# Combine phase: shared-expert transposes and their copies moved one chunk further ahead, with load order and root buffers adapted

A Trainium2 kernel in raw Bass, reviewed for correctness before it was run.

## The reference

~~~python
import numpy as np
import jax
import jax.numpy as jnp
def _softmax(x, axis=-1):
    return jax.nn.softmax(x, axis=axis)
def _gelu(x):
    return jax.nn.gelu(x, approximate=True)
def _silu(x):
    return jax.nn.silu(x)
def _sigmoid(x):
    return jax.nn.sigmoid(x)
def _layernorm(x, axis=-1, eps=1e-05):
    m = jnp.mean(x, axis=axis, keepdims=True)
    v = jnp.var(x, axis=axis, keepdims=True)
    return (x - m) / jnp.sqrt(v + eps)
def _scatter_add(tgt, idx, src, axis=0):
    return tgt.at[idx].add(src)
def _segment_sum(src, seg, n):
    return jax.ops.segment_sum(src, seg, n)
kernel_name = 'mk_sandwich_d1_jaxref_r4_6f48b5'
def setup_inputs(seed: int=0):
    np.random.seed(seed)
    _w = jnp.asarray
    def _L0_attn_setup():
        import jax, jax.numpy as jnp
        import numpy as np
        D_MODEL, D_HIDDEN = (256, 512)
        B, L = (4, 1024)
        def _lin(x, w, b=None):
            y = jnp.einsum('bld,od->blo', x, w)
            return y if b is None else y + b
        def _depthwise_conv(x, conv_w, conv_b):
            lhs = jnp.transpose(x, (0, 2, 1))
            y = jax.lax.conv_general_dilated(lhs, conv_w, window_strides=(1,), padding=[(1, 1)], dimension_numbers=('NCH', 'OIH', 'NCH'), feature_group_count=D_MODEL)
            y = y + conv_b[None, :, None]
            return jnp.transpose(y, (0, 2, 1))
        key = jax.random.key(seed)
        ks = jax.random.split(key, 16)
        r = lambda k, shape, s: s * jax.random.normal(k, shape, dtype=jnp.float32)
        inp = {'x': r(ks[0], (B, L, D_MODEL), 1.0), 'w1': r(ks[1], (D_MODEL, D_MODEL), 0.02), 'w2': r(ks[2], (D_MODEL, D_MODEL), 0.02), 'w3': r(ks[3], (D_MODEL, D_MODEL), 0.02), 'conv_w': r(ks[4], (D_MODEL, 1, 3), 0.1), 'conv_b': r(ks[5], (D_MODEL,), 0.02), 'A_w': r(ks[6], (D_HIDDEN, D_MODEL), 0.001), 'A_b': jnp.ones((D_HIDDEN,), jnp.float32), 'B_w': r(ks[7], (D_HIDDEN, D_MODEL), 0.02), 'B_b': jnp.zeros((D_HIDDEN,), jnp.float32), 'C_w': r(ks[8], (D_MODEL, D_HIDDEN), 0.02), 'C_b': jnp.zeros((D_MODEL,), jnp.float32), 'D_w': r(ks[9], (D_MODEL, D_MODEL), 0.02), 'D_b': jnp.zeros((D_MODEL,), jnp.float32), 'dl_w': r(ks[10], (D_HIDDEN, D_MODEL), 0.001), 'dl_b': -5.0 * jnp.ones((D_HIDDEN,), jnp.float32)}
        return inp
    _L0_attn_in = _L0_attn_setup()
    def _L0_ffn_setup():
        import jax, jax.numpy as jnp
        import numpy as np
        B, S, D, F, E, K = (4, 512, 256, 1024, 8, 2)
        FS = 256
        LN_EPS = 1e-05
        def _swiglu(x, gu_w, dn_w):
            gate, up = jnp.split(x @ gu_w, 2, axis=-1)
            gate = jnp.clip(gate, -10.0, 10.0)
            return jax.nn.silu(gate) * up @ dn_w
        key = jax.random.key(seed)
        ks = jax.random.split(key, 6)
        s = 0.02
        return {'x': jax.random.normal(ks[0], (B, S, D), jnp.float32), 'ln_gamma': jnp.ones((D,), jnp.float32), 'ln_beta': jnp.zeros((D,), jnp.float32), 'router_w': jax.random.normal(ks[1], (D, E), jnp.float32) * s, 'gate_up_w': jax.random.normal(ks[2], (E, D, 2 * F), jnp.float32) * s, 'down_w': jax.random.normal(ks[3], (E, F, D), jnp.float32) * s, 'shared_gate_up_w': jax.random.normal(ks[4], (D, 2 * FS), jnp.float32) * s, 'shared_down_w': jax.random.normal(ks[5], (FS, D), jnp.float32) * s}
    _L0_ffn_in = _L0_ffn_setup()
    _d = {'L0_attn_x': _L0_attn_in['x'], 'L0_attn_w1': _L0_attn_in['w1'], 'L0_attn_w2': _L0_attn_in['w2'], 'L0_attn_w3': _L0_attn_in['w3'], 'L0_attn_conv_w': _L0_attn_in['conv_w'], 'L0_attn_conv_b': _L0_attn_in['conv_b'], 'L0_attn_A_w': _L0_attn_in['A_w'], 'L0_attn_A_b': _L0_attn_in['A_b'], 'L0_attn_B_w': _L0_attn_in['B_w'], 'L0_attn_B_b': _L0_attn_in['B_b'], 'L0_attn_C_w': _L0_attn_in['C_w'], 'L0_attn_C_b': _L0_attn_in['C_b'], 'L0_attn_D_w': _L0_attn_in['D_w'], 'L0_attn_D_b': _L0_attn_in['D_b'], 'L0_attn_dl_w': _L0_attn_in['dl_w'], 'L0_attn_dl_b': _L0_attn_in['dl_b'], 'L0_ffn_ln_gamma': _L0_ffn_in['ln_gamma'], 'L0_ffn_ln_beta': _L0_ffn_in['ln_beta'], 'L0_ffn_router_w': _L0_ffn_in['router_w'], 'L0_ffn_gate_up_w': _L0_ffn_in['gate_up_w'], 'L0_ffn_down_w': _L0_ffn_in['down_w'], 'L0_ffn_shared_gate_up_w': _L0_ffn_in['shared_gate_up_w'], 'L0_ffn_shared_down_w': _L0_ffn_in['shared_down_w']}
    _x0 = _d['L0_attn_x']
    _d['L0_attn_x'] = jax.random.normal(jax.random.fold_in(jax.random.key(seed), 1), (4, 1024, 256), dtype=_x0.dtype)
    del _x0
    return _d
def reference(L0_attn_x, L0_attn_w1, L0_attn_w2, L0_attn_w3, L0_attn_conv_w, L0_attn_conv_b, L0_attn_A_w, L0_attn_A_b, L0_attn_B_w, L0_attn_B_b, L0_attn_C_w, L0_attn_C_b, L0_attn_D_w, L0_attn_D_b, L0_attn_dl_w, L0_attn_dl_b, L0_ffn_ln_gamma, L0_ffn_ln_beta, L0_ffn_router_w, L0_ffn_gate_up_w, L0_ffn_down_w, L0_ffn_shared_gate_up_w, L0_ffn_shared_down_w):
    def _L0_attn_ref(x, w1, w2, w3, conv_w, conv_b, A_w, A_b, B_w, B_b, C_w, C_b, D_w, D_b, dl_w, dl_b):
        import jax, jax.numpy as jnp
        import numpy as np
        D_MODEL, D_HIDDEN = (256, 512)
        B, L = (4, 1024)
        def _lin(x, w, b=None):
            y = jnp.einsum('bld,od->blo', x, w)
            return y if b is None else y + b
        def _depthwise_conv(x, conv_w, conv_b):
            lhs = jnp.transpose(x, (0, 2, 1))
            y = jax.lax.conv_general_dilated(lhs, conv_w, window_strides=(1,), padding=[(1, 1)], dimension_numbers=('NCH', 'OIH', 'NCH'), feature_group_count=D_MODEL)
            y = y + conv_b[None, :, None]
            return jnp.transpose(y, (0, 2, 1))
        x = _lin(x, w1)
        x = _depthwise_conv(x, conv_w, conv_b)
        x = jax.nn.silu(x)
        x_delta = jax.nn.softplus(_lin(x, dl_w, dl_b))
        A_t = _lin(x, A_w, A_b)
        A_bar = jnp.exp(-x_delta * A_t)
        B_x = _lin(x, B_w, B_b)
        A_cum = jnp.cumprod(A_bar, axis=1)
        h = jnp.cumsum(B_x * A_cum, axis=1)
        ssm_out = _lin(h, C_w, C_b) + _lin(x, D_w, D_b)
        x_res = jax.nn.silu(_lin(ssm_out, w2))
        z = ssm_out * x_res
        out = ssm_out + _lin(z, w3)
        return out
    def _L0_ffn_ref(x, ln_gamma, ln_beta, router_w, gate_up_w, down_w, shared_gate_up_w, shared_down_w):
        import jax, jax.numpy as jnp
        import numpy as np
        B, S, D, F, E, K = (4, 512, 256, 1024, 8, 2)
        FS = 256
        LN_EPS = 1e-05
        def _swiglu(x, gu_w, dn_w):
            gate, up = jnp.split(x @ gu_w, 2, axis=-1)
            gate = jnp.clip(gate, -10.0, 10.0)
            return jax.nn.silu(gate) * up @ dn_w
        b, s, d = x.shape
        xf = x.reshape(-1, d)
        mu = jnp.mean(xf, axis=-1, keepdims=True)
        var = jnp.var(xf, axis=-1, keepdims=True)
        xn = (xf - mu) * jax.lax.rsqrt(var + LN_EPS) * ln_gamma + ln_beta
        logits = xn @ router_w
        probs = jax.nn.softmax(logits, axis=-1)
        topv, topi = jax.lax.top_k(probs, K)
        topv = topv / jnp.sum(topv, axis=-1, keepdims=True)
        comb = jnp.sum(jax.nn.one_hot(topi, E, dtype=xn.dtype) * topv[..., None], axis=1)
        out = jnp.zeros_like(xf)
        for e in range(E):
            out = out + comb[:, e:e + 1] * _swiglu(xn, gate_up_w[e], down_w[e])
        out = out + _swiglu(xn, shared_gate_up_w, shared_down_w)
        return out.reshape(b, s, d)
    x = L0_attn_x
    x = x + _layernorm(_L0_attn_ref(_layernorm(x, axis=-1), L0_attn_w1, L0_attn_w2, L0_attn_w3, L0_attn_conv_w, L0_attn_conv_b, L0_attn_A_w, L0_attn_A_b, L0_attn_B_w, L0_attn_B_b, L0_attn_C_w, L0_attn_C_b, L0_attn_D_w, L0_attn_D_b, L0_attn_dl_w, L0_attn_dl_b), axis=-1)
    x = x + _layernorm(_L0_ffn_ref(_layernorm(x, axis=-1), L0_ffn_ln_gamma, L0_ffn_ln_beta, L0_ffn_router_w, L0_ffn_gate_up_w, L0_ffn_down_w, L0_ffn_shared_gate_up_w, L0_ffn_shared_down_w), axis=-1)
    return x
_drawn_inputs = setup_inputs
def setup_inputs(seed=0):
    import zlib
    import numpy as np
    out = dict(_drawn_inputs(seed))
    spreads = {'L0_attn_A_b': (1.0, 0.2),
     'L0_attn_B_b': (0.0, 0.1),
     'L0_attn_C_b': (0.0, 0.1),
     'L0_attn_D_b': (0.0, 0.1),
     'L0_attn_dl_b': (-5.0, 0.2),
     'L0_ffn_ln_gamma': (1.0, 0.2),
     'L0_ffn_ln_beta': (0.0, 0.1)}
    factors = {'L0_attn_A_w': 52.368, 'L0_attn_D_w': 4.325, 'L0_attn_dl_w': 55.353}
    for name, (base, spread) in spreads.items():
        noise = np.random.default_rng([zlib.crc32(name.encode()), seed]).standard_normal(out[name].shape)
        drawn = base * np.exp(spread * noise) if base else spread * noise
        out[name] = jnp.asarray(drawn.astype(out[name].dtype))
    for name, factor in factors.items():
        out[name] = (out[name] * factor).astype(out[name].dtype)
    return out
~~~

## The kernel before

This version passed the check below.

Parts that the change does not touch are left out, as marked.

~~~python
import concourse.bass as bass
from concourse import mybir
from contextlib import ExitStack
F32 = mybir.dt.float32
F32R = mybir.dt.float32r
I32 = mybir.dt.int32
ALU = mybir.AluOpType
ACT = mybir.ActivationFunctionType
AX = mybir.AxisListType
P = 128
B, L, D, H = 4, 1024, 256, 512
E, F, FS, K = 8, 1024, 256, 2
T = B * L
DC, HC, FC, SC = D // P, H // P, F // P, FS // P
HALF = 512
HT = HALF // P
LT = L // P
TT = T // P
EPS = 1e-5
CLIP = 10.0
EXP_CAP = 1e9
W1_AT, DL_AT, A_AT, B_AT = 0, DC * D, DC * (D + H), DC * (D + 2 * H)
C_AT = DC * (D + 3 * H)
DD_AT = C_AT + HC * D
W2_AT, W3_AT = DD_AT + DC * D, DD_AT + 2 * DC * D
RT_AT = W3_AT + DC * D
W_COLS = RT_AT + DC * E
SGU_AT, SDN_AT = 0, DC * 2 * FS
S_COLS = SDN_AT + SC * D
V_CW, V_CB = 0, 3 * DC
V_AB = V_CB + DC
V_BB, V_DLB = V_AB + HC, V_AB + 2 * HC
V_CDB = V_DLB + HC
V_G, V_BE = V_CDB + 2 * DC, V_CDB + 3 * DC
V_COLS = V_BE + DC
def split_weights(nc, weights, consts, w_hi, w_lo, vec, ident, ident_r, zeros, ones, neg_half, eps):
    with ExitStack() as ctx:
        raw = ctx.enter_context(nc.sbuf_tensor("raw_w", [P, W_COLS], F32))
        loaded = [ctx.enter_context(nc.semaphore(f"prep_loaded{i}")) for i in range(len(weights))]
        vec_loaded = ctx.enter_context(nc.semaphore("vec_loaded"))
        hi_ready = ctx.enter_context(nc.semaphore("prep_hi"))
        lo_ready = ctx.enter_context(nc.semaphore("prep_lo"))
        made = ctx.enter_context(nc.semaphore("consts_made"))
# ... lines 44 to 76 left out
        def _(pool):
            nc.gpsimd.memset(ident[:, :], 0.0).then_inc(made, 1)
            pool.wait_ge(made, 1)
            nc.gpsimd.affine_select(out=ident[:, :], in_=ident[:, :], compare_op=ALU.not_equal, fill=1.0,
                                    base=0, pattern=[[-1, P]], channel_multiplier=1).then_inc(made, 2)
def mixer(nc, x, xs_dram, x1_dram, n_dram, pick, val, slot_f, fill, w_hi, w_lo, vec, ident, ident_r, zeros, ones, neg_half, eps):
    with ExitStack() as ctx:
        def sb(name, shape, dt=F32):
            return ctx.enter_context(nc.sbuf_tensor(name, shape, dt))
        def sem(name):
            return ctx.enter_context(nc.semaphore(name))
# ... lines 88 to 141 left out
        banks = [ctx.enter_context(nc.psum_tensor(f"bank{i}", [P, HALF], F32)) for i in range(8)]
# ... lines 143 to 168 left out
        LINKS = 20 + 2 * K
        UNITS = [(half, j) for half in range(2) for j in range(HC)]
        NU = len(UNITS)
        HH = ((h_hi, h_lo), (xt_hi[:, :, :].rearrange("p c (a l) -> p (c a) l", l=HALF),
                             xt_lo[:, :, :].rearrange("p c (a l) -> p (c a) l", l=HALF)))
        S_BANKS = ((6, 7), (4, 5))
        U_BANKS = (0, 1, 2, 3)
        BESIDE_A = [([(1, 1)], []), ([], [(0, 9)]), ([], [(0, 10)]), ([], [(0, 11)]),
                    ([], [(1, 2), (1, 3)]), ([], [(1, 4), (1, 5)])]
        BESIDE_C = [[(1, 6)], [(1, 7)], [(1, 8)], [(1, 9)], [(1, 10)], [(1, 11)],
                    [(0, 1), (0, 2)], [(0, 3), (0, 4)], [(0, 5), (0, 6)], [(0, 7), (0, 8)]]
        def run(eng, a_stage, c_step, d_stage):
            def turn(b, first):
                for a in range(6):
                    if not first:
# ... lines 184 to 231 left out
        def _(pe):
# ... lines 233 to 286 left out
            def d_stage(k, half, d):
# ... lines 288 to 313 left out
                if d == 4:
                    pe.wait_ge(g_ready, 2 * k + 2)
                    pe.wait_ge(z_lo_ready, k + 1)
                    for t in range(HT):
# ... lines 318 to 320 left out
                        for c in range(DC):
                            w3 = slice(W3_AT + c * D, W3_AT + (c + 1) * D)
                            product_t(out, z_hi[:, c, toks], z_lo[:, c, toks], w_hi[:, w3], w_lo[:, w3], c == 0, False)
                        for c in range(DC):
                            part = banks[6 + t // 2][:, at + c * P:at + (c + 1) * P]
                            nc.tensor.matmul(part, s_out_hi[:, c, toks], ident_r[:, :], start=False, stop=False)
                            i = nc.tensor.matmul(part, s_out_lo[:, c, toks], ident_r[:, :], start=False, stop=c == DC - 1)
                        i.then_inc(w3_done, 1)
                if d == 7:
# ... lines 330 to 347 left out
                if d == 10:
                    pe.wait_ge(counted, k + 1)
                    if isinstance(k, int) and k == 0:
                        pe.wait_ge(before_made, 1)
                    nc.tensor.matmul(banks[6][:, 0:E], before[:, :], count[:, :], start=True, stop=True)
                    nc.tensor.matmul(banks[6][:, E:2 * E], ones[:, 0:P], count[:, :], start=True, stop=True).then_inc(counts_done, 1)
            run(pe, a_stage, c_step, d_stage)
        @block.scalar
# ... lines 356 to 434 left out
        def _(dve):
# ... lines 436 to 444 left out
            def a_stage(b, a):
                if a == 0:
                    dve.wait_ge(x_loaded, b * 16 + 16)
                    moments(lambda t: x_in[:, t, :], st, mv, LT, a_order, b * 3 + 1, mv_ready)
                    dve.wait_ge(mv_ready, b + 1)
                    dve.wait_ge(rs_ready, b + 1)
                    for t in range(LT):
                        i = nc.vector.tensor_scalar(x_in[:, t, :], x_in[:, t, :], mv[:, t, 0:1], rs[:, t:t + 1],
                                                    ALU.subtract, ALU.mult)
                    i.then_inc(xn_ready, 1)
# ... lines 455 to 615 left out
            run(dve, a_stage, c_step, d_stage)
        @block.gpsimd
        def _(pool):
            def chain(order, first, steps):
                for n, (out, x0, x1, op) in enumerate(steps):
                    i = nc.gpsimd.tensor_tensor(out, x0, x1, op)
                    if n < len(steps) - 1:
                        i.then_inc(order, 1)
                        pool.wait_ge(order, first + n + 1)
                return i
            def a_stage(b, a):
                if a == 0:
                    pool.wait_ge(mv_ready, b + 1)
                    chain(pool_a, b, [(ve[:, :], mv[:, :, 1], eps[:, 0:LT], ALU.add),
                                      (rs[:, :], ve[:, :], neg_half[:, 0:LT], ALU.pow)]).then_inc(rs_ready, 1)
            def c_step(b, n):
                if n >= 2:
                    m = n - 2
                    half, j = UNITS[m]
                    if half == 0:
                        pool.wait_ge(acum_ready, b * NU + m + 1)
                        nc.gpsimd.tensor_tensor(carry_a[:, j:j + 1], a_cum[:, HALF - 1:HALF], ones[:, 0:1],
                                                ALU.mult).then_inc(carried, 1)
                        pool.wait_ge(h_ready, b * NU + m + 1)
                        nc.gpsimd.tensor_tensor(carry_h[:, j:j + 1], h[:, m % 2, HALF - 1:HALF], ones[:, 0:1],
                                                ALU.mult).then_inc(carried, 1)
                    pool.wait_ge(h_hi_ready, b * NU + m + 1)
                    nc.gpsimd.tensor_tensor(HH[half][1][:, j, :], h[:, m % 2, :], HH[half][0][:, j, :],
                                            ALU.subtract).then_inc(h_lo_ready, 1)
            def d_stage(k, half, d):
                if d == 5:
                    pool.wait_ge(mv2_ready, k + 1)
                    chain(pool_d, k * 7, [(ve2[:, :], mv2[:, 0:HT, 1], eps[:, 0:HT], ALU.add),
                                          (rs2[:, :], ve2[:, :], neg_half[:, 0:HT], ALU.pow)]).then_inc(rs2_ready, 1)
                if d == 6:
                    var = mv2[:, HT:2 * HT, 1]
                    pool.wait_ge(mv3_ready, k + 1)
                    chain(pool_d, k * 7 + 1, [(ve3[:, :], var, eps[:, 0:HT], ALU.add),
                                              (rs3[:, :], ve3[:, :], neg_half[:, 0:HT], ALU.pow),
                                              (ve4[:, :], var, rs3[:, :], ALU.mult),
                                              (ve4[:, :], ve4[:, :], rs3[:, :], ALU.mult),
                                              (ve4[:, :], ve4[:, :], eps[:, 0:HT], ALU.add),
                                              (ve4[:, :], ve4[:, :], neg_half[:, 0:HT], ALU.pow),
                                              (rs4[:, :], ve4[:, :], rs3[:, :], ALU.mult)]).then_inc(rs4_ready, 1)
                if d == 11:
                    pool.wait_ge(slots_ready, k + 2)
                    pool.sem_inc(pool_seen, 1)
                    for t in range(HT):
                        for m in range(K):
                            nc.gpsimd.indirect_dma_start(
                                out=xs_dram, out_offset=bass.IndirectOffsetOnAxis(ap=slot_now[:, t, m:m + 1], axis=0),
                                in_=n2[:, t, :], in_offset=None).then_inc(scattered, 16)
            nc.gpsimd.memset(before[:, :], 1.0).then_inc(before_set, 1)
            pool.wait_ge(before_set, 1)
            nc.gpsimd.affine_select(out=before[:, :], in_=before[:, :], compare_op=ALU.is_gt, fill=0.0,
                                    base=0, pattern=[[1, P]], channel_multiplier=-1).then_inc(before_made, 1)
            pool.sem_inc(h_lo_ready, 2)
# ... lines 673 to 678 left out
G = 384
GT = G // P
NG = (T * K + E * (G - 1)) // G
CW = 4 * P + D
MAXG = T // G + 1
CAP = T + G
TC = 4
NC = TT // TC
def token_rows(dram):
    return dram.rearrange("b l d -> (b l) d").rearrange("(c t p) d -> c p t d", t=TC, p=P)
def plan(nc, shared, s_hi, s_lo, xs_dram, pick, val, slot_f, fill, slot, weight, group_expert, group_row, zeros):
    with ExitStack() as ctx:
        def sb(name, shape, dt=F32):
            return ctx.enter_context(nc.sbuf_tensor(name, shape, dt))
        def sem(name):
            return ctx.enter_context(nc.semaphore(name))
# ... lines 695 to 713 left out
        steps, ends_ready, ends_cleared = sem("plan_steps"), sem("ends_ready"), sem("ends_cleared")
        loaded = [sem(f"shared_loaded{i}") for i in range(len(shared))]
        s_hi_ready = sem("shared_hi")
        block = ctx.enter_context(nc.Block())
        @block.sync
        def _(sp):
            for n, (at, src, chunks) in enumerate(shared):
                sp.dma_start(raw_s[:, at:at + chunks * src.shape[1]].rearrange("p (c n) -> p c n", c=chunks),
                             src.rearrange("(c p) n -> p c n", p=P)).then_inc(loaded[n], 16)
# ... lines 723 to 729 left out
        def _(act):
            for n, (at, src, chunks) in enumerate(shared):
                cols = slice(at, at + chunks * src.shape[1])
                act.wait_ge(loaded[n], 16)
                nc.scalar.activation(s_hi[:, cols], raw_s[:, cols], ACT.Copy).then_inc(s_hi_ready, 1)
        @block.gpsimd
        def _(pool):
            for n, (at, src, chunks) in enumerate(shared):
                cols = slice(at, at + chunks * src.shape[1])
                pool.wait_ge(s_hi_ready, n + 1)
                nc.gpsimd.tensor_tensor(s_lo[:, cols], raw_s[:, cols], s_hi[:, cols], ALU.subtract)
        @block.vector
        def _(dve):
# ... lines 743 to 791 left out
def experts(nc, w_e, xs_dram, y_dram, group_expert, group_row, vec, ident):
    with ExitStack() as ctx:
        def sb(name, shape, dt=F32):
            return ctx.enter_context(nc.sbuf_tensor(name, shape, dt))
        def sem(name):
            return ctx.enter_context(nc.semaphore(name))
        RAW, RING, AHEAD, LAG = 4, FC, 5, 2
# ... lines 799 to 809 left out
        gate_ps = [ctx.enter_context(nc.psum_tensor(f"gate_ps{i}", [P, 512], F32)) for i in range(2)]
        up_ps = [ctx.enter_context(nc.psum_tensor(f"up_ps{i}", [P, 512], F32)) for i in range(2)]
        x_ps = ctx.enter_context(nc.psum_tensor("x_ps", [P, 512], F32))
        down_ps = [ctx.enter_context(nc.psum_tensor(f"down_ps{i}", [P, 512], F32)) for i in range(GT)]
# ... lines 814 to 821 left out
        block = ctx.enter_context(nc.Block())
        def groups(eng, turn):
            turn(0, 0)
            with eng.Fori(0, (NG - 1) // 2) as i:
                for k in range(2):
                    turn(i * 2 + 1 + k, 1 - k)
        assert NG % 2 == 1
        @block.sync
        def _(sp):
# ... lines 831 to 841 left out
            def expert_of(g):
                return sp.value_load(group_expert[0:1, bass.ds(g, 1)], min_val=0, max_val=E - 1)
            def turn(g, par):
                e = expert_of(g)
                for f in range(FC):
# ... lines 847 to 851 left out
            load_rows(0, 0)
            turn(0, 0)
            turn(1, 1)
            turn(2, 0)
            with sp.Fori(0, (NG - 3) // 2) as i:
                for k in range(2):
                    g = i * 2 + 3 + k
                    store_y(g - 3, 0 if k == 0 else 1)
                    turn(g, 1 - k)
            e = expert_of(NG)
            for f in range(AHEAD):
# ... lines 863 to 868 left out
        def _(pe):
            def turn_rows(g, par, c):
                if c == 0:
                    pe.wait_ge(rows_loaded[par], (g_half(g, par)) * 16 + 16)
                pe.wait_ge(x_f_ready, g * DC + c + 1)
                for t in range(GT):
                    i = nc.tensor.transpose(x_ps[:, t * P:(t + 1) * P], rows[:, par, t, c * P:(c + 1) * P], ident[:, :])
                i.then_inc(x_turned, 1)
            def gate_up(g, par, f):
# ... lines 878 to 881 left out
                for ps, at, done in ((gate_ps, 0, gate_done), (up_ps, 2 * P, up_done)):
                    out = ps[f % 2][:, 0:G]
                    for c in range(DC):
                        cols = slice(at + c * P, at + (c + 1) * P)
                        nc.tensor.matmul(out, e_hi[:, f, cols], xg_hi[:, par, c, :], start=c == 0, stop=False)
                        nc.tensor.matmul(out, e_hi[:, f, cols], xg_lo[:, par, c, :], start=False, stop=False)
                        i = nc.tensor.matmul(out, e_lo[:, f, cols], xg_hi[:, par, c, :], start=False, stop=c == DC - 1)
                    i.then_inc(done, 1)
            def down(g, f):
# ... lines 891 to 893 left out
                for t in range(GT):
                    toks = slice(t * P, (t + 1) * P)
                    out = down_ps[t][:, 0:D]
                    nc.tensor.matmul(out, hg_hi[:, f % 4, toks], e_hi[:, f, 4 * P:CW], start=f == 0, stop=False)
                    nc.tensor.matmul(out, hg_hi[:, f % 4, toks], e_lo[:, f, 4 * P:CW], start=False, stop=False)
                    i = nc.tensor.matmul(out, hg_lo[:, f % 4, toks], e_hi[:, f, 4 * P:CW], start=False, stop=f == FC - 1)
                i.then_inc(down_done, 1)
            def turn(g, par):
                for f in range(FC):
                    gate_up(g, par, f)
# ... lines 904 to 909 left out
            for c in range(DC):
                turn_rows(0, 0, c)
            groups(pe, turn)
            for f in range(FC - LAG, FC):
                down(NG - 1, f)
        @block.scalar
        def _(act):
# ... lines 917 to 920 left out
            def rows_hi(g, par, c):
                act.wait_ge(x_turned, g * DC + c + 1)
                nc.scalar.activation(xg_hi[:, par, c, :], x_ps[:, 0:G], ACT.Identity,
                                     bias=vec[:, V_BE + c:V_BE + c + 1],
                                     scale=vec[:, V_G + c:V_G + c + 1]).then_inc(x_hi_ready, 1)
            def turn(g, par):
                for f in range(FC):
                    act.wait_ge(clipped, g * FC + f + 1)
# ... lines 929 to 938 left out
            for f in range(AHEAD):
                split(0, f)
            groups(act, turn)
        @block.vector
        def _(dve):
# ... lines 944 to 950 left out
            def copy_y(g, par):
                dve.wait_ge(down_done, (g + 1) * FC + FC)
                dve.wait_ge(y_stored[par], (g_half(g, par)) * 16 + 16)
                for t in range(GT):
                    i = nc.vector.tensor_copy(y[:, par, t, :], down_ps[t][:, 0:D])
                i.then_inc(y_ready, 1)
            def turn(g, par):
                for f in range(FC):
                    if f == LAG and not (isinstance(g, int) and g == 0):
# ... lines 960 to 977 left out
            for c in range(DC):
                rows_lo(0, 0, c)
            groups(dve, turn)
            copy_y(NG - 1, 0)
        @block.gpsimd
        def _(pool):
            def split(g, f):
                pool.wait_ge(hi_ready, g * FC + f + 1)
                nc.gpsimd.tensor_tensor(e_lo[:, f, :], raw[:, f % RAW, :], e_hi[:, f, :], ALU.subtract).then_inc(lo_ready, 1)
            pool.sem_inc(lo_ready, RAW)
            for f in range(AHEAD):
                split(0, f)
            def turn(g, par):
                for f in range(FC):
                    ahead = f + AHEAD
                    split(g + ahead // FC, ahead % FC)
            groups(pool, turn)
def g_half(g, par):
    if isinstance(g, int):
        return g // 2
    return (g - par) // 2
def combine(nc, y_dram, n_dram, x1_dram, out, slot, weight, s_hi, s_lo, vec, ident, neg_half, eps):
    with ExitStack() as ctx:
        def sb(name, shape, dt=F32):
            return ctx.enter_context(nc.sbuf_tensor(name, shape, dt))
        def sem(name):
            return ctx.enter_context(nc.semaphore(name))
        x1 = sb("c_x1", [P, 2, TC, D])
        n_rows = sb("c_n", [P, 2, TC, D])
        ye = sb("c_ye", [P, 2, TC, K, D])
        acc = sb("c_acc", [P, 2, TC, D])
        nt_hi = sb("nt_hi", [P, DC, HALF], F32R)
        nt_lo = sb("nt_lo", [P, DC, HALF], F32R)
        nt_f = sb("nt_f", [P, DC, HALF])
        gate = sb("c_gate", [P, SC, HALF])
        hid_hi = sb("hid_hi", [P, SC, HALF], F32R)
        hid_lo = sb("hid_lo", [P, SC, HALF], F32R)
        st = sb("c_st", [P, TC, 6])
        mv = sb("c_mv", [P, 2, TC, 2])
        ve = sb("c_ve", [P, TC])
        rs = sb("c_rs", [P, TC])
        nt_ps, gate_ps, up_ps, down_ps = ([ctx.enter_context(nc.psum_tensor(f"{name}{i}", [P, HALF], F32)) for i in range(2)]
                                          for name in ("nt_ps", "c_gate_ps", "c_up_ps", "c_down_ps"))
        x1_loaded = [sem(f"c_x1_loaded{i}") for i in range(2)]
        n_loaded = [sem(f"c_n_loaded{i}") for i in range(2)]
        gathered = [sem(f"gathered{i}") for i in range(2)]
        stored = [sem(f"out_stored{i}") for i in range(2)]
        nt_done, nt_hi_ready, nt_f_ready, nt_lo_ready = sem("nt_done"), sem("nt_hi_ready"), sem("nt_f_ready"), sem("nt_lo_ready")
        gate_done, up_done, down_done = sem("c_gate_done"), sem("c_up_done"), sem("c_down_done")
        clipped, silu_ready, hid_ready = sem("c_clipped"), sem("c_silu"), sem("c_hid_ready")
        hid_hi_ready, hid_lo_ready = sem("c_hid_hi"), sem("c_hid_lo")
        mixed, mixed_one, order, seen = sem("c_mixed"), sem("c_mixed_one"), sem("c_order"), sem("c_seen")
        moments_ready, rs_ready, ve_ready = sem("c_moments"), sem("c_rs_ready"), sem("c_ve_ready")
        normed, out_ready = sem("c_normed"), sem("c_out_ready")
        block = ctx.enter_context(nc.Block())
        def steps(eng, turn):
            turn(0, 0, True)
            with eng.Fori(0, (NC - 2) // 2) as i:
                for k in range(2):
                    turn(i * 2 + 1 + k, 1 - k, True)
            turn(NC - 1, 1, False)
        assert NC % 2 == 0
        @block.sync
        def _(sp):
            def load_n(c, par):
                sp.dma_start(n_rows[:, par, :, :], token_rows(n_dram)[c, :, :, :]).then_inc(n_loaded[par], 16)
            def load_x1(c, par):
                sp.dma_start(x1[:, par, :, :], token_rows(x1_dram)[c, :, :, :]).then_inc(x1_loaded[par], 16)
            def store(c, par):
                sp.wait_ge(out_ready, c + 3)
                sp.dma_start(token_rows(out)[c, :, :, :], x1[:, par, :, :]).then_inc(stored[par], 16)
            for par in range(2):
                load_n(par, par)
                load_x1(par, par)
            with sp.Fori(0, (NC - 2) // 2) as i:
                for par in range(2):
                    c = i * 2 + par
                    sp.wait_ge(nt_done, c * DC + DC)
                    load_n(c + 2, par)
                    store(c, par)
                    sp.wait_ge(stored[par], i * 16 + 16)
                    load_x1(c + 2, par)
            for par in range(2):
                store(NC - 2 + par, par)
            for par in range(2):
                sp.wait_ge(stored[par], 16 * (NC // 2))
        @block.gpsimd
        def _(pool):
            def roots(c):
                pool.wait_ge(moments_ready, c + 1)
                if c >= 1:
                    pool.wait_ge(normed, c)
                nc.gpsimd.tensor_tensor(ve[:, :], mv[:, c % 2, :, 1], eps[:, 0:TC], ALU.add).then_inc(ve_ready, 1)
                pool.wait_ge(ve_ready, c + 1)
                nc.gpsimd.tensor_tensor(rs[:, :], ve[:, :], neg_half[:, 0:TC], ALU.pow).then_inc(rs_ready, 1)
            for c in range(NC):
                if c >= 2:
                    pool.wait_ge(mixed, c - 1)
                for t in range(TC):
                    for k in range(K):
                        nc.gpsimd.indirect_dma_start(
                            out=ye[:, c % 2, t, k, :], out_offset=None, in_=y_dram,
                            in_offset=bass.IndirectOffsetOnAxis(ap=slot[:, c * TC + t, k:k + 1], axis=0)
                        ).then_inc(gathered[c % 2], 16)
                if c >= 1:
                    roots(c - 1)
            roots(NC - 1)
        @block.tensor
        def _(pe):
            def turned(c, par):
                pe.wait_ge(n_loaded[par], g_half(c, par) * 16 + 16)
                pe.wait_ge(nt_hi_ready, c * DC + DC)
                pe.wait_ge(nt_f_ready, c * DC + DC)
                for f in range(DC):
                    for t in range(TC):
                        i = nc.tensor.transpose(nt_ps[f][:, t * P:(t + 1) * P], n_rows[:, par, t, f * P:(f + 1) * P],
                                                ident[:, :])
                    i.then_inc(nt_done, 1)
            def gate_up(c):
                pe.wait_ge(nt_lo_ready, c + 1)
                pe.wait_ge(hid_ready, c * SC + SC)
                for f in range(SC):
                    for ps, at, done in ((gate_ps, 0, gate_done), (up_ps, FS, up_done)):
                        for m in range(DC):
                            cols = slice(SGU_AT + m * 2 * FS + at + f * P, SGU_AT + m * 2 * FS + at + (f + 1) * P)
                            nc.tensor.matmul(ps[f][:, :], s_hi[:, cols], nt_hi[:, m, :], start=m == 0, stop=False)
                            nc.tensor.matmul(ps[f][:, :], s_hi[:, cols], nt_lo[:, m, :], start=False, stop=False)
                            i = nc.tensor.matmul(ps[f][:, :], s_lo[:, cols], nt_hi[:, m, :], start=False, stop=m == DC - 1)
                        i.then_inc(done, 1)
            def down(c):
                pe.wait_ge(mixed_one, c + 1)
                pe.wait_ge(hid_lo_ready, c + 1)
                for t in range(TC):
                    toks = slice(t * P, (t + 1) * P)
                    out_ps = down_ps[t // 2][:, (t % 2) * D:(t % 2 + 1) * D]
                    for f in range(SC):
                        cols = slice(SDN_AT + f * D, SDN_AT + (f + 1) * D)
                        nc.tensor.matmul(out_ps, hid_hi[:, f, toks], s_hi[:, cols], start=f == 0, stop=False)
                        nc.tensor.matmul(out_ps, hid_hi[:, f, toks], s_lo[:, cols], start=False, stop=False)
                        i = nc.tensor.matmul(out_ps, hid_lo[:, f, toks], s_hi[:, cols], start=False, stop=f == SC - 1)
                i.then_inc(down_done, 1)
            def turn(c, par, beside):
                if beside:
                    turned(c + 1, 1 - par)
                    gate_up(c + 1)
                    down(c + 1)
            turned(0, 0)
            gate_up(0)
            down(0)
            steps(pe, turn)
        @block.scalar
        def _(act):
            def shared(c):
                for f in range(DC):
                    act.wait_ge(nt_done, c * DC + f + 1)
                    if f == 0:
                        act.wait_ge(up_done, c * SC + SC)
                    b, g = vec[:, V_BE + f:V_BE + f + 1], vec[:, V_G + f:V_G + f + 1]
                    nc.scalar.activation(nt_hi[:, f, :], nt_ps[f][:, :], ACT.Identity, bias=b, scale=g).then_inc(nt_hi_ready, 1)
                    nc.scalar.activation(nt_f[:, f, :], nt_ps[f][:, :], ACT.Identity, bias=b, scale=g).then_inc(nt_f_ready, 1)
                for f in range(SC):
                    act.wait_ge(clipped, c * SC + f + 1)
                    nc.scalar.activation(gate[:, f, :], gate[:, f, :], ACT.Silu).then_inc(silu_ready, 1)
                act.wait_ge(down_done, c + 1)
                act.wait_ge(hid_ready, c * SC + SC + SC)
                nc.scalar.activation(hid_hi[:, :, :], gate[:, :, :], ACT.Copy).then_inc(hid_hi_ready, 1)
            def turn(c, par, beside):
                if beside:
                    shared(c + 1)
            act.sem_inc(nt_hi_ready, DC)
            act.sem_inc(nt_f_ready, DC)
            shared(0)
            steps(act, turn)
        @block.vector
        def _(dve):
            def nt_low(c):
                dve.wait_ge(nt_f_ready, c * DC + 2 * DC)
                nc.vector.tensor_tensor(nt_lo[:, :, :], nt_f[:, :, :], nt_hi[:, :, :], ALU.subtract).then_inc(nt_lo_ready, 1)
            def clip(c, f):
                dve.wait_ge(gate_done, c * SC + f + 1)
                nc.vector.tensor_scalar(gate[:, f, :], gate_ps[f][:, :], CLIP, -CLIP, ALU.min, ALU.max).then_inc(clipped, 1)
            def times_up(c, f):
                dve.wait_ge(silu_ready, c * SC + f + 1)
                dve.wait_ge(up_done, c * SC + f + 1 + SC)
                nc.vector.tensor_tensor(gate[:, f, :], up_ps[f][:, :], gate[:, f, :], ALU.mult).then_inc(hid_ready, 1)
            def hid_low(c):
                dve.wait_ge(hid_hi_ready, c + 1)
                nc.vector.tensor_tensor(hid_lo[:, :, :], gate[:, :, :], hid_hi[:, :, :], ALU.subtract).then_inc(hid_lo_ready, 1)
            def mix(c, par, m):
                if m == 0:
                    dve.wait_ge(out_ready, c + 1)
                    dve.wait_ge(down_done, c + 2)
                    dve.wait_ge(gathered[par], g_half(c, par) * 16 * TC * K + 16 * TC * K)
                for t in range(TC):
                    before = down_ps[t // 2][:, (t % 2) * D:(t % 2 + 1) * D] if m == 0 else acc[:, par, t, :]
                    j = nc.vector.scalar_tensor_tensor(out=acc[:, par, t, :], in0=ye[:, par, t, m, :],
                                                       scalar=weight[:, bass.ds(c * TC + t, 1), m:m + 1].rearrange("p t k -> p (t k)"),
                                                       in1=before, op0=ALU.mult, op1=ALU.add)
                j.then_inc(mixed_one if m == 0 else mixed, 1)
            def stats(c, par):
                dve.wait_ge(mixed, c + 1)
                for t in range(TC):
                    j = nc.vector.bn_stats(st[:, t, :], acc[:, par, t, :])
                j.then_inc(order, 1)
                dve.wait_ge(order, c + 1)
                dve.sem_inc(seen, 1)
                for t in range(TC):
                    j = nc.vector.bn_aggr(mv[:, par, t, :], st[:, t, :])
                j.then_inc(moments_ready, 1)
            def norm(c, par):
                dve.wait_ge(rs_ready, c + 1)
                for t in range(TC):
                    j = nc.vector.tensor_scalar(acc[:, par, t, :], acc[:, par, t, :], mv[:, par, t, 0:1], rs[:, t:t + 1],
                                                ALU.subtract, ALU.mult)
                j.then_inc(normed, 1)
            def finish(c, par):
                dve.wait_ge(normed, c + 1)
                dve.wait_ge(x1_loaded[par], g_half(c, par) * 16 + 16)
                nc.vector.tensor_tensor(x1[:, par, :, :], x1[:, par, :, :], acc[:, par, :, :], ALU.add).then_inc(out_ready, 1)
            def turn(c, par, beside):
                first = isinstance(c, int) and c == 0
                if beside:
                    nt_low(c + 1)
                mix(c, par, 0)
                if beside:
                    clip(c + 1, 0)
                    clip(c + 1, 1)
                dve.wait_ge(mixed_one, c + 2)
                mix(c, par, 1)
                if beside:
                    times_up(c + 1, 0)
                    times_up(c + 1, 1)
                stats(c, par)
                if beside:
                    hid_low(c + 1)
                if not first:
                    norm(c - 1, 1 - par)
                    finish(c - 1, 1 - par)
            dve.sem_inc(mixed_one, 1)
            dve.sem_inc(out_ready, 2)
            dve.sem_inc(hid_ready, SC)
            dve.sem_inc(up_done, SC)
            dve.sem_inc(down_done, 1)
            nt_low(0)
            clip(0, 0)
            clip(0, 1)
            times_up(0, 0)
            times_up(0, 1)
            hid_low(0)
            steps(dve, turn)
            norm(NC - 1, 1)
            finish(NC - 1, 1)
def program(nc, d, out):
    scratch = lambda name, shape: nc.dram_tensor(name, shape, F32, kind="Internal").ap()
    x1_dram = scratch("x1_scratch", (B, L, D))
    n_dram = scratch("n_scratch", (B, L, D))
    xs_dram = scratch("xs_scratch", (E * CAP, D))
    y_dram = scratch("y_scratch", (NG * G, D))
    with ExitStack() as ctx:
        def sb(name, shape, dt=F32):
            return ctx.enter_context(nc.sbuf_tensor(name, shape, dt))
        vec = sb("vec", [P, V_COLS])
        slot = sb("slot", [P, TT, K], I32)
        weight = sb("weight", [P, TT, K])
        group_expert = sb("group_expert", [P, NG + 1], I32)
        group_row = sb("group_row", [P, NG + 1], I32)
        s_hi, s_lo = sb("s_hi", [P, S_COLS], F32R), sb("s_lo", [P, S_COLS], F32R)
        ident = sb("ident", [P, P])
        neg_half = sb("neg_half", [P, LT])
        eps = sb("eps", [P, LT])
        with ExitStack() as first:
            def sb1(name, shape, dt=F32):
                return first.enter_context(nc.sbuf_tensor(name, shape, dt))
# ... lines 1251 to 1256 left out
            split_weights(nc, [(W1_AT, d["w1_t"], DC), (DL_AT, d["dl_w_t"], DC), (A_AT, d["A_w_t"], DC),
                               (B_AT, d["B_w_t"], DC), (C_AT, d["C_w_t"], HC), (DD_AT, d["D_w_t"], DC),
                               (W2_AT, d["w2_t"], DC), (W3_AT, d["w3_t"], DC), (RT_AT, d["router"], DC)],
                          d["vecs"], w_hi, w_lo, vec, ident, ident_r, zeros, ones, neg_half, eps)
            mixer(nc, d["x"], xs_dram, x1_dram, n_dram, pick, val, slot_f, fill, w_hi, w_lo, vec, ident, ident_r,
                  zeros, ones, neg_half, eps)
            plan(nc, [(SGU_AT, d["sgu"], DC), (SDN_AT, d["sdn"], SC)], s_hi, s_lo, xs_dram, pick, val, slot_f, fill,
                 slot, weight, group_expert, group_row, zeros)
        experts(nc, d["w_e"], xs_dram, y_dram, group_expert, group_row, vec, ident)
        combine(nc, y_dram, n_dram, x1_dram, out, slot, weight, s_hi, s_lo, vec, ident, neg_half, eps)
def kernel(**inputs):
    import numpy as np
    import concourse.bacc as bacc
    from concourse.bass_utils import run_bass_kernel_spmd as run
    a = {k.replace("L0_attn_", "").replace("L0_ffn_", "f_"): np.asarray(v) for k, v in inputs.items()}
    cols = lambda v: v.reshape(-1, P).T
# ... lines 1273 to 1280 left out
    arrays = {k: np.ascontiguousarray(v) for k, v in arrays.items()}
    nc = bacc.Bacc("TRN2", target_bir_lowering=False, num_devices=1)
    d = {k: nc.dram_tensor(k, v.shape, mybir.dt.from_np(v.dtype), kind="ExternalInput").ap() for k, v in arrays.items()}
    out = nc.dram_tensor("out", (B, L, D), F32, kind="ExternalOutput").ap()
# ... lines 1285 to 1287 left out
~~~

## The change

The combine phase handles eight chunks of four token tiles, and the shared expert of the next chunk runs beside the mixing of the current one. The change moves the transposes of the normalised rows, their high and low copies included, to two chunks ahead, so that the gate and up matmuls of the next chunk can start at the head of a turn. The sync engine now loads `n_rows` ahead of the `x1` store and reload. `ve` and `rs` get two halves, so a chunk's root no longer waits for the previous chunk's normalisation.

~~~diff
--- before.py
+++ after.py
@@ -1013,10 +1013,10 @@
         hid_hi = sb("hid_hi", [P, SC, HALF], F32R)
         hid_lo = sb("hid_lo", [P, SC, HALF], F32R)
         st = sb("c_st", [P, TC, 6])
         mv = sb("c_mv", [P, 2, TC, 2])
-        ve = sb("c_ve", [P, TC])
-        rs = sb("c_rs", [P, TC])
+        ve = sb("c_ve", [P, 2, TC])
+        rs = sb("c_rs", [P, 2, TC])
         nt_ps, gate_ps, up_ps, down_ps = ([ctx.enter_context(nc.psum_tensor(f"{name}{i}", [P, HALF], F32)) for i in range(2)]
                                           for name in ("nt_ps", "c_gate_ps", "c_up_ps", "c_down_ps"))
         x1_loaded = [sem(f"c_x1_loaded{i}") for i in range(2)]
         n_loaded = [sem(f"c_n_loaded{i}") for i in range(2)]
@@ -1030,13 +1030,15 @@
         moments_ready, rs_ready, ve_ready = sem("c_moments"), sem("c_rs_ready"), sem("c_ve_ready")
         normed, out_ready = sem("c_normed"), sem("c_out_ready")
         block = ctx.enter_context(nc.Block())
         def steps(eng, turn):
-            turn(0, 0, True)
-            with eng.Fori(0, (NC - 2) // 2) as i:
-                for k in range(2):
-                    turn(i * 2 + 1 + k, 1 - k, True)
-            turn(NC - 1, 1, False)
+            for c in range(2):
+                turn(c, c, 2)
+            with eng.Fori(1, NC // 2 - 1) as i:
+                for par in range(2):
+                    turn(i * 2 + par, par, 2)
+            for par in range(2):
+                turn(NC - 2 + par, par, 1 - par)
         assert NC % 2 == 0
         @block.sync
         def _(sp):
             def load_n(c, par):
@@ -1048,29 +1050,36 @@
                 sp.dma_start(token_rows(out)[c, :, :, :], x1[:, par, :, :]).then_inc(stored[par], 16)
             for par in range(2):
                 load_n(par, par)
                 load_x1(par, par)
-            with sp.Fori(0, (NC - 2) // 2) as i:
+            def n_next(c, par):
+                sp.wait_ge(nt_done, c * DC + DC)
+                load_n(c + 2, par)
+            def x1_next(c, par):
+                store(c, par)
+                sp.wait_ge(stored[par], g_half(c, par) * 16 + 16)
+                load_x1(c + 2, par)
+            n_next(0, 0)
+            with sp.Fori(0, (NC - 4) // 2) as i:
                 for par in range(2):
-                    c = i * 2 + par
-                    sp.wait_ge(nt_done, c * DC + DC)
-                    load_n(c + 2, par)
-                    store(c, par)
-                    sp.wait_ge(stored[par], i * 16 + 16)
-                    load_x1(c + 2, par)
+                    n_next(i * 2 + par + 1, 1 - par)
+                    x1_next(i * 2 + par, par)
+            n_next(NC - 3, 1)
+            for par in range(2):
+                x1_next(NC - 4 + par, par)
             for par in range(2):
                 store(NC - 2 + par, par)
             for par in range(2):
                 sp.wait_ge(stored[par], 16 * (NC // 2))
         @block.gpsimd
         def _(pool):
             def roots(c):
                 pool.wait_ge(moments_ready, c + 1)
-                if c >= 1:
-                    pool.wait_ge(normed, c)
-                nc.gpsimd.tensor_tensor(ve[:, :], mv[:, c % 2, :, 1], eps[:, 0:TC], ALU.add).then_inc(ve_ready, 1)
+                if c >= 2:
+                    pool.wait_ge(normed, c - 1)
+                nc.gpsimd.tensor_tensor(ve[:, c % 2, :], mv[:, c % 2, :, 1], eps[:, 0:TC], ALU.add).then_inc(ve_ready, 1)
                 pool.wait_ge(ve_ready, c + 1)
-                nc.gpsimd.tensor_tensor(rs[:, :], ve[:, :], neg_half[:, 0:TC], ALU.pow).then_inc(rs_ready, 1)
+                nc.gpsimd.tensor_tensor(rs[:, c % 2, :], ve[:, c % 2, :], neg_half[:, 0:TC], ALU.pow).then_inc(rs_ready, 1)
             for c in range(NC):
                 if c >= 2:
                     pool.wait_ge(mixed, c - 1)
                 for t in range(TC):
@@ -1115,39 +1124,47 @@
                         nc.tensor.matmul(out_ps, hid_hi[:, f, toks], s_hi[:, cols], start=f == 0, stop=False)
                         nc.tensor.matmul(out_ps, hid_hi[:, f, toks], s_lo[:, cols], start=False, stop=False)
                         i = nc.tensor.matmul(out_ps, hid_lo[:, f, toks], s_hi[:, cols], start=False, stop=f == SC - 1)
                 i.then_inc(down_done, 1)
-            def turn(c, par, beside):
-                if beside:
-                    turned(c + 1, 1 - par)
+            def turn(c, par, later):
+                if later >= 1:
                     gate_up(c + 1)
+                if later >= 2:
+                    turned(c + 2, par)
+                if later >= 1:
                     down(c + 1)
             turned(0, 0)
             gate_up(0)
+            turned(1, 1)
             down(0)
             steps(pe, turn)
         @block.scalar
         def _(act):
-            def shared(c):
+            def turned(c):
                 for f in range(DC):
                     act.wait_ge(nt_done, c * DC + f + 1)
                     if f == 0:
                         act.wait_ge(up_done, c * SC + SC)
                     b, g = vec[:, V_BE + f:V_BE + f + 1], vec[:, V_G + f:V_G + f + 1]
                     nc.scalar.activation(nt_hi[:, f, :], nt_ps[f][:, :], ACT.Identity, bias=b, scale=g).then_inc(nt_hi_ready, 1)
                     nc.scalar.activation(nt_f[:, f, :], nt_ps[f][:, :], ACT.Identity, bias=b, scale=g).then_inc(nt_f_ready, 1)
+            def hidden(c):
                 for f in range(SC):
                     act.wait_ge(clipped, c * SC + f + 1)
                     nc.scalar.activation(gate[:, f, :], gate[:, f, :], ACT.Silu).then_inc(silu_ready, 1)
                 act.wait_ge(down_done, c + 1)
                 act.wait_ge(hid_ready, c * SC + SC + SC)
                 nc.scalar.activation(hid_hi[:, :, :], gate[:, :, :], ACT.Copy).then_inc(hid_hi_ready, 1)
-            def turn(c, par, beside):
-                if beside:
-                    shared(c + 1)
+            def turn(c, par, later):
+                if later >= 1:
+                    hidden(c + 1)
+                if later >= 2:
+                    turned(c + 2)
             act.sem_inc(nt_hi_ready, DC)
             act.sem_inc(nt_f_ready, DC)
-            shared(0)
+            turned(0)
+            hidden(0)
+            turned(1)
             steps(act, turn)
         @block.vector
         def _(dve):
             def nt_low(c):
@@ -1186,31 +1203,31 @@
                 j.then_inc(moments_ready, 1)
             def norm(c, par):
                 dve.wait_ge(rs_ready, c + 1)
                 for t in range(TC):
-                    j = nc.vector.tensor_scalar(acc[:, par, t, :], acc[:, par, t, :], mv[:, par, t, 0:1], rs[:, t:t + 1],
+                    j = nc.vector.tensor_scalar(acc[:, par, t, :], acc[:, par, t, :], mv[:, par, t, 0:1], rs[:, par, t:t + 1],
                                                 ALU.subtract, ALU.mult)
                 j.then_inc(normed, 1)
             def finish(c, par):
                 dve.wait_ge(normed, c + 1)
                 dve.wait_ge(x1_loaded[par], g_half(c, par) * 16 + 16)
                 nc.vector.tensor_tensor(x1[:, par, :, :], x1[:, par, :, :], acc[:, par, :, :], ALU.add).then_inc(out_ready, 1)
-            def turn(c, par, beside):
+            def turn(c, par, later):
                 first = isinstance(c, int) and c == 0
-                if beside:
-                    nt_low(c + 1)
                 mix(c, par, 0)
-                if beside:
+                if later >= 1:
                     clip(c + 1, 0)
                     clip(c + 1, 1)
                 dve.wait_ge(mixed_one, c + 2)
                 mix(c, par, 1)
-                if beside:
+                if later >= 1:
                     times_up(c + 1, 0)
                     times_up(c + 1, 1)
                 stats(c, par)
-                if beside:
+                if later >= 1:
                     hid_low(c + 1)
+                if later >= 2:
+                    nt_low(c + 2)
                 if not first:
                     norm(c - 1, 1 - par)
                     finish(c - 1, 1 - par)
             dve.sem_inc(mixed_one, 1)
@@ -1223,8 +1240,9 @@
             clip(0, 1)
             times_up(0, 0)
             times_up(0, 1)
             hid_low(0)
+            nt_low(1)
             steps(dve, turn)
             norm(NC - 1, 1)
             finish(NC - 1, 1)
 def program(nc, d, out):
~~~

## The check

The check is the build for the chip, then a run in the instruction-level simulator with its race detector on. The run must end, and the outputs must be finite and agree with the reference within bounds. The ways it can end:

A. it passes
B. a data race: two accesses to the same memory (SBUF, PSUM or DRAM) that nothing orders, a PSUM bank conflict among them
C. a semaphore race: a wait that different increments can meet, or an increment or clear that is not ordered with a wait and can change what the wait sees
D. deadlock or hang: instructions wait on each other for ever, whether the build finds the cycle, the simulator stops, or the run times out
E. NaN or inf turns up in an output or on the way
F. wrong values: finite, but they differ from the reference by more than the check allows
G. a read of memory that was never written or still holds another tile's data, or an access out of bounds
H. the build refuses the kernel: no space, an operand or instruction that the hardware rules do not allow, or a check of the builder such as low-precision accumulation
I. the chip stops the program with an error

## The review, before the run

The constants are NC=8, TC=4, DC=SC=K=2.

**Turn coverage.** `steps` runs turns 0 and 1, then `Fori(1, 3)` gives 2 to 5, then 6 with `later`=1 and 7 with `later`=0. With the prologue, `turned`, `gate_up`, `down`, `hidden` and `nt_low` each cover chunks 0 to 7 exactly once.

**nt_ps.** PE `turned(c)` waits `nt_hi_ready` and `nt_f_ready` at 2c+2. ACT seeds 2 and adds 2 per chunk, so this means ACT has finished chunk c-1. Safe.

**nt_hi, nt_f, nt_lo (single buffers, now written earlier).** ACT `turned(c)` waits `up_done >= c*SC + SC`. DVE seeds 2, so this means `gate_up(c-1)` is complete. That in turn waited for `nt_low(c-1)`, so every reader is done. `nt_low(c)` waits `nt_f_ready >= 2c+4`, which is ACT's chunk c, so `nt_lo` is free as well. In the prologue, `nt_low(1)` waits for 6 = 2+4, behind `up_done` 4 from `gate_up(0)`.

**gate_ps, up_ps, down_ps.** `gate_up(c)` waits `hid_ready >= 2c+2`, so `times_up(c-1)` is done. `down(c)` waits `mixed_one >= c+1`, so `mix(c-1, 0)` has read the banks. The eight PSUM tensors fill one bank each, so the moved transposes share no bank with an open group.

**gate, hid_hi, hid_lo.** `hidden(c)` waits `down_done >= c+1`, which is `down(c-1)`. `clip(c+1)` follows `mix(c,0)`, which waited for `down(c)` and hence `hid_low(c)`. Safe.

**n_rows and the sync order.** The sequence is n_next(0), then n_next(1), x1_next(0), n_next(2), x1_next(1), n_next(3), x1_next(2), n_next(4), x1_next(3), then n_next(5), x1_next(4), x1_next(5), and two stores. Rows 2 to 7 are each loaded once with the right parity, after `nt_done` says the old rows were read. `turned(4,0)` waits `n_loaded[0]` at 48, the third load.

**Deadlock, the least trusted place.** DVE now has `nt_low(c+2)` in front of `norm(c-1)` and `finish(c-1)`. `finish(c)` runs in turn c+1, behind `nt_low(c+3)`, which needs row chunk c+3. `n_next(c+1)` loads that chunk and stands before `x1_next(c)`, the wait on `finish(c)`. The old order, n_next(c) next to x1_next(c), would have closed a cycle; this order does not. At the tail, n_next(5) loads rows 7 before x1_next(4). On PE, `turned(c+2)` precedes `down(c+1)` but needs only its rows and ACT's chunk c+1, finished in the previous ACT turn. ACT's `hidden(c+1)` waits for `down(c)`, also from the previous PE turn.

**rs, ve, mv.** `roots(c)` waits `normed >= c-1`, so `norm(c-2)` has read that half of `rs`. The same chain passes through the `rs_ready` of `roots(c-2)`, so `ve` is free too. `norm` reads `rs[:, par, t:t+1]` of the matching parity. `mv` already had two halves, and `bn_aggr` of chunk c follows `norm(c-2)`.

**acc and x1.** `mix(c,0)` waits `out_ready >= c+1`, which is `finish(c-2)` after the seed of 2. `store(c)` waits c+3. `stored[par]` reaches 16, 32, 48 before the reloads and 64 at the end.

**Semaphores with two incrementers.** `up_done` and `down_done` are seeded by DVE before `nt_low(0)`. PE increments them only after work that depends on that, so the seed cannot be confused with a matmul's increment.

**Symbolic indices.** In the DVE loop, `finish(c - 1, 1 - par)` with par=0 gives `(2i-2)//2`. The loop starts at i=1, so it never goes negative. The row index in the sync loop peaks at 6.

**Space, numerics, initialisation.** The cost is 32 extra bytes per partition. The arithmetic is unchanged, and nothing is read before it is written.

Chances: A 89%, B 3%, C 2%, D 3%, E 0.5%, F 1%, G 0.5%, H 1%, I 0%.

Forecast: A

## The result

The version passed the check.

## Which parts matter

Each of these was run through the same check:

- the change without its part at lines 1017 to 1038 (from `ve = sb("c_ve", [P, TC])`) of the kernel before: was refused by the build ("IndexError: too many indices for AP: access pattern is 2-dimensional, but 3 were indexed /   line 1282, in program: combine(nc, y_dram, n_dram, x1_dram, out, slot, weight, s_hi, s_lo, vec, ident, neg_half, eps) /   line 1071, in combine: @block.gpsimd")
- the change without its part at lines 1052 to 1072 (from `with sp.Fori(0, (NC - 2) // 2) as i:`) of the kernel before: was refused by the build ("AssertionError: tensor_tensor free size mismatch: AP[0] has 8 elements per partition, AP[1] has 4 elements per partition /   line 1277, in program: combine(nc, y_dram, n_dram, x1_dram, out, slot, weight, s_hi, s_lo, vec, ident, neg_half, eps) /   line 1066, in combine: @block.gpsimd")

## Why

The two part-removal runs do not decide the ordering. One left `ve` and `rs` two-dimensional while `roots` indexed three dimensions, and the build refused it with the IndexError. The other kept the old `roots` on the doubled buffers and was refused for 8 against 4 elements per partition. They show that the buffer shapes and `roots` must change together, and nothing about the new load order. What follows rests on the full pass and on the code.

**The sync queue.** In DVE's turn c, `nt_low(c + 2)` stands before `finish(c - 1, 1 - par)`. It needs ACT's and PE's `turned(c+2)`, and so the rows loaded by `n_next(c)`. In the sync engine's code `n_next(c)` stands before `x1_next(c-1)`, whose `store` waits for `finish(c-1)`. The load is therefore issued before the wait that depends on it.

With the old order and everything else new, sync would reach `store(0)` before the load of rows 3. `finish(0)` lies in DVE turn 1, behind `nt_low(3)`, which needs rows 3. Sync would wait for DVE and DVE for sync, for ever (not run). The new order also holds at the tail: `n_next(NC - 3, 1)` loads rows 7 before `x1_next(4)`.

**DVE against ACT inside a turn.** ACT runs `hidden(c + 1)` and then `turned(c + 2)`. `hidden(c+1)` needs `clip(c+1)` and `times_up(c+1)`. DVE issues both before `nt_low(c + 2)`. With `nt_low(c + 2)` at the head of the turn, where the old `nt_low` stood, DVE would wait for ACT's `turned(c+2)`. ACT would be held in `hidden(c+1)` by a clip that follows in DVE's own queue (not run).

**Single transposed buffers.** `nt_hi`, `nt_f` and `nt_lo` are not doubled, although they are filled two chunks ahead of the mixing. ACT's `act.wait_ge(up_done, c * SC + SC)`, with DVE's seed of 2, means that `gate_up(c-1)` is complete before chunk c overwrites `nt_hi`. `nt_low(c)` waits for ACT's chunk c, so `nt_lo` inherits that order. On PE, `gate_up(c + 1)` stands before `turned(c + 2)`, as it did across turns before the change, so ACT's wait on `nt_done` also comes after those matmuls in PE's program order. Whether a lower `up_done` wait would still be accepted was not run.

**The transpose banks.** PE's `turned(c)` waits for `nt_hi_ready` and `nt_f_ready` at 2c+2. With ACT's seed of 2, chunk c-1 has then been copied out. The eight PSUM tensors take one bank each, so the moved transposes share no bank with an accumulation group.

**The roots.** `pool.wait_ge(normed, c - 1)` means that `norm(c-2)` has finished, the last reader of half c % 2 of `rs`. That norm had waited for `rs_ready` of chunk c-2, so the same half of `ve` is free too. The weaker wait on the old single `rs` would have let the root of chunk c overwrite values that `norm(c-1)` still needed (not run).

**Counts.** DVE's turns are 0 and 1, then 2 to 5 in `Fori(1, NC // 2 - 1)`, then 6 and 7. With the prologue each helper covers chunks 0 to 7 once. Rows 2 to 7 are each loaded once.

The evidence does not settle which of the unchanged waits has slack, or whether the change makes the kernel faster.

## On a chip

The pass does not show whether the earlier work gains time on a chip. The Trainium skill's SBUF page says that a VectorE instruction with two SBUF inputs contends with a GpSimd instruction that reads SBUF, so the moved `nt_low` and the `roots` may block each other there; no chip run is shown.

## The review in hindsight

The forecast was right. The deciding step was the deadlock paragraph: "`n_next(c+1)` loads that chunk and stands before `x1_next(c)`, the wait on `finish(c)`." It compared the place of `nt_low` and `finish` in DVE's queue with the place of the load and the store in the sync queue.

Two smaller points are thin. The remark that the old order "would have closed a cycle" was not counted out; chunk 0 shows it, with `store(0)` ahead of the load of rows 3. The order of `clip` and `times_up` before `nt_low(c + 2)` on DVE, which keeps ACT's `hidden(c+1)` from blocking, was not named, although moving `nt_low` back to the head of the turn would close a cycle.

## What to carry to other kernels

When a stage is moved one chunk further ahead, follow every queue that feeds it: a load needed sooner must also stand before any wait in the same queue that depends on its consumer. For each buffer that stays single, find the wait that proves the last reader is done, seeds counted. When a buffer gets a second half, change its shape, every index and the reuse wait together; here the build refused both versions in which shape and indexing disagreed.
